# A change to a kernel

A Trainium2 kernel in raw Bass. Each change is traced through the code before it is run; then its result is given, and at the end why.

## The inputs

From the reference program:

~~~python
kernel_name = 'mk_xattn_ffn_d2_seqx_r8_b74d92'
~~~

The reference program's inputs, by name, type and shape:

~~~text
x: float32 [8, 128, 128]
ctx_1024: float32 [8, 128, 128]
L0_xattn_Wq1: float32 [128, 512]
L0_xattn_Wk1: float32 [128, 512]
L0_xattn_Wv1: float32 [128, 512]
L0_xattn_Wq2: float32 [128, 512]
L0_xattn_Wk2: float32 [128, 512]
L0_xattn_Wv2: float32 [128, 512]
L0_xattn_alpha_attn: float32 []
L0_xattn_Wout: float32 [512, 128]
L0_xattn_bout: float32 [128]
L0_ffn_Wg: float32 [128, 8]
L0_ffn_We: float32 [128, 128]
L0_ffn_be: float32 [128]
L1_xattn_Wq: float32 [128, 512]
L1_xattn_Wk: float32 [128, 512]
L1_xattn_Wv: float32 [128, 512]
L1_xattn_Wo: float32 [512, 128]
L1_xattn_bo: float32 [128]
L1_ffn_router_w: float32 [8, 128]
L1_ffn_W1: float32 [8, 128, 512]
L1_ffn_b1: float32 [8, 512]
L1_ffn_W2: float32 [8, 512, 128]
L1_ffn_b2: float32 [8, 128]
~~~

## The kernel

This version passes the check below. Parts that the changes do not touch are left out, as marked.

~~~python
from contextlib import ExitStack
import concourse.bass as bass
from concourse import mybir
ALU = mybir.AluOpType
ACT = mybir.ActivationFunctionType
AX = mybir.AxisListType
F32 = mybir.dt.float32
BF16 = mybir.dt.bfloat16
I32 = mybir.dt.int32
U32 = mybir.dt.uint32
F16 = mybir.dt.float16
EPS = 1e-5
def two_layers(nc, x, ctx_1024, L0_xattn_Wq1, L0_xattn_Wk1, L0_xattn_Wv1, L0_xattn_Wq2, L0_xattn_Wk2,
               L0_xattn_Wv2, L0_xattn_alpha_attn, L0_xattn_Wout, L0_xattn_bout, L0_ffn_Wg, L0_ffn_We,
               L0_ffn_be, L1_xattn_Wq, L1_xattn_Wk, L1_xattn_Wv, L1_xattn_Wo, L1_xattn_bo,
               L1_ffn_router_w, L1_ffn_W1, L1_ffn_b1, L1_ffn_W2, L1_ffn_b2, out):
    NT, P, D = x.shape
    INNER = L0_xattn_Wq1.shape[1]
    DH = 64
    H = INNER // DH
    C = INNER // P
    E = L0_ffn_Wg.shape[1]
    FF = L1_ffn_W1.shape[2]
    FC = FF // P
    T = NT * P
    SCALE = float(DH) ** -0.5
    CAP0 = T // E
    CAP1 = -(-(T * 5) // (E * 4))
    REM = CAP1 - P
    GR = -(-(E - 1) * REM // P)
    ST = E - 1 + GR
    PER = P // REM
    FAR = 2048.0
    ROW = 2 * D
# ... lines 35 to 37 left out
    with ctx:
        def sb(name, shape, dt=F32):
            return ctx.enter_context(nc.sbuf_tensor(name, shape, dt))
        def sems(names):
            return [ctx.enter_context(nc.semaphore(n)) for n in names.split()]
        m0, m1, s_even, s_odd, t_even, t_odd, o_a, o_b = [
            ctx.enter_context(nc.psum_tensor(n, [P, 512], F32))
            for n in ("m0", "m1", "s_even", "s_odd", "t_even", "t_odd", "o_a", "o_b")]
        s_bank, t_bank = (s_even, s_odd), (t_even, t_odd)
        def chunks(bank):
            return bank[:, :].rearrange("p (c n) -> p c n", c=C)
        ident = sb("ident", [P, P])
        ones = sb("ones", [P, P], BF16)
        before = sb("before", [P, P], BF16)
# ... lines 52 to 120 left out
        pick_id = sb("pick_id", [P, NT, 2, E], F16)
        at_rank = sb("at_rank", [P, NT, CAP1], F16)
        g_idx = sb("g_idx", [P, ST], U32)
        s_idx = sb("s_idx", [P, ST], U32)
# ... lines 125 to 135 left out
        rows_dram = nc.dram_tensor("rows_dram", [T, ROW], F32, kind="Internal").ap()
# ... lines 137 to 155 left out
        def half(n, par):
            return 2 * n - 1 + par
        def both(n):
            return 2 * n
# ... lines 160 to 170 left out
        pick_id_s, at_rank_s, idx_mm, g_idx_s, s_idx_s, rows_stored = sems(
            "pick_id_s at_rank_s idx_mm g_idx_s s_idx_s rows_stored")
# ... lines 173 to 179 left out
        def before_d1(k, c, d2_s, dl_s):
            return (dl_s, k - 1) if c else (d2_s, k)
# ... lines 182 to 185 left out
        ORDER = [5, 6, 7, 1, 2, 3, 4]
        GATHER_FOR = [[4], [8], [5], [6], [0, 7], [1], [2], [3]]
        GATHERS = [j for js in GATHER_FOR for j in js]
        ROWS_OF = {1: [4], 2: [5], 3: [6, 8], 4: [0], 5: [1], 6: [2], 7: [7, 3]}
        ROWS = [j for e in range(1, E) for j in ROWS_OF[e]]
        def rows_used(j):
            return (E - 1 - PER) * REM if j == E else P
        def experts_of(j):
            e0 = PER * (j - (E - 1))
            return slice(e0, min(e0 + PER, E - 1))
# ... lines 196 to 221 left out
            def next_tile(n):
                sp.wait_ge(n_xn, n)
                sp.wait_ge(xb_s, n)
                sp.dma_start(x_in[:, :], x[bass.ds(n, 1)].rearrange("a p d -> (a p) d")).then_inc(x_in_s, 16)
                sp.wait_ge(n_mm, n)
                sp.dma_start(ctx_in[:, :], ctx_1024[bass.ds(n, 1)].rearrange("a p d -> (a p) d")).then_inc(ctx_in_s, 16)
                sp.dma_start(w1[:, bass.ds(n, 1), :].rearrange("p a f -> p (a f)"),
                             w1_d[:, bass.ds(n, 1), :].rearrange("p a f -> p (a f)")).then_inc(w1_in, 16)
                sp.dma_start(w2[:, bass.ds(n, 1), :, :].rearrange("p a c n -> p (a c) n"),
                             w2_d[:, bass.ds(n, 1), :, :].rearrange("p a c n -> p (a c) n")).then_inc(w2_in, 16)
# ... lines 232 to 252 left out
        def _(pool):
# ... lines 254 to 256 left out
            nc.gpsimd.memset(eps_col[:, :], EPS).then_inc(const_s, 1)
            pool.wait_ge(const_s, 4)
            nc.gpsimd.affine_select(out=ident[:, :], in_=ident[:, :], compare_op=ALU.not_equal, fill=1.0, base=0,
                                    pattern=[[-1, P]], channel_multiplier=1).then_inc(const_s, 1)
            def rstd(mv, r, mv_s, r_s, n):
                pool.wait_ge(mv_s, both(n))
                nc.gpsimd.tensor_tensor(r[:, 0:1], mv[:, 1:2], eps_col[:, :], ALU.add).then_inc(r_s, 1)
                pool.wait_ge(r_s, both(n) - 1)
                nc.gpsimd.tensor_tensor(r[:, 1:2], r[:, 0:1], minus_half[:, :], ALU.pow).then_inc(r_s, 1)
            def residual(k):
                pool.wait_ge(x_in_s, 16 * (k + 1))
                nc.gpsimd.tensor_tensor(xb[:, :], x_in[:, :], bout_b[:, :], ALU.add).then_inc(xb_s, 1)
            rstd(mv_n, rstd_n, n_mv, n_rstd, 1)
            pool.dma_start(alpha[:, 0:1], L0_xattn_alpha_attn.rearrange("(a b) -> a b", a=1).broadcast_to([P, 1])).then_inc(alpha_in, 16)
            nc.gpsimd.affine_select(out=before[:, :], in_=ones[:, :], compare_op=ALU.is_gt, fill=0.0, base=0,
                                    pattern=[[1, P]], channel_multiplier=-1).then_inc(const_s, 1)
            nc.gpsimd.memset(pick_sum[:, :], 0.0).then_inc(const_s, 1)
            for e in range(E):
                nc.gpsimd.memset(first_first[:, e:e + 1], float(E - e)).then_inc(const_s, 1)
            pool.wait_ge(bout_in, 16)
            residual(0)
            def count_choice(n):
                pool.wait_ge(loc_mm, n)
                nc.gpsimd.tensor_tensor(pick_sum[:, :], pick_sum[:, :], pick[:, :], ALU.add).then_inc(pick_sum_s, 1)
            def x2_and_bias(n, c):
                pool.wait_ge(x2_s, n)
                if c:
                    pool.wait_ge(x3_s, n - 1)
                nc.gpsimd.tensor_tensor(xb2[:, :], x2[:, :], bo_b[:, :], ALU.add).then_inc(xb2_s, 1)
            def move_vl(n, c):
                pool.wait_ge(vl_sb, n)
                if c:
                    pool.wait_ge(ob_mm, n - 1)
                nc.gpsimd.tensor_tensor(pool_carrier[:, :], eps_col[:, :], eps_col[:, :], ALU.add)
                nc.gpsimd.tensor_copy(vl[:, :, :], vl_next[:, :, :]).then_inc(vl_moved, 1)
            def step(k, b, c, nxt):
# ... lines 293 to 302 left out
                if b:
                    x2_and_bias(nB, c)
                if c:
                    pool.wait_ge(x3_s, nC)
                    nc.gpsimd.tensor_copy(rows_all[:, bass.ds(k - 2, 1), D:2 * D].rearrange("p a d -> p (a d)"),
                                          x3[:, :]).then_inc(x3_all_s, 1)
                    pool.wait_ge(c_h, nC)
                    nc.gpsimd.tensor_copy(rows_all[:, bass.ds(k - 2, 1), 0:D].rearrange("p a d -> p (a d)"),
                                          h_c[:, :]).then_inc(h_all_s, 1)
                    pool.wait_ge(ct_sb, nC)
                    nc.gpsimd.tensor_copy(ht_all[:, bass.ts(k - 2, P)], h_ct[:, :]).then_inc(ht_all_s, 1)
                rstd(mv_b, rstd_b, b_mv, b_rstd, nA)
                if nxt:
                    pool.wait_ge(x1_s, nA)
                    residual(k + 1)
            step(0, False, False, True)
            nc.gpsimd.iota(token[:, 0, :], [[P, NT]], base=0, channel_multiplier=1,
                           allow_small_or_imprecise_dtypes=True).then_inc(const_s, 1)
            nc.gpsimd.iota(token[:, 1, :], [[P, NT]], base=-int(FAR), channel_multiplier=1,
                           allow_small_or_imprecise_dtypes=True).then_inc(const_s, 1)
            nc.gpsimd.iota(ranks_of[:, :], [[1, CAP1]], base=0, channel_multiplier=0,
                           allow_small_or_imprecise_dtypes=True).then_inc(const_s, 1)
            nc.gpsimd.memset(minus_one[:, :], -1.0)
            nc.gpsimd.memset(pick_id[:, :, :, :], 0.0).then_inc(const_s, 1)
            pool.wait_ge(stage_b_in, 96)
            step(1, True, False, True)
            with pool.Fori(2, NT - 1) as k:
                step(k, True, True, True)
            step(NT - 1, True, True, False)
            rstd(mv_2, rstd_2, b2_mv, b2_rstd, NT)
            pool.wait_ge(b2_rstd, both(NT))
            nc.gpsimd.tensor_tensor(minus_r2[:, :], rstd_2[:, 1:2], minus_one[:, :], ALU.mult).then_inc(b2_rstd, 1)
            rstd(mv_c, rstd_c, c_mv, c_rstd, NT - 1)
            move_vl(NT, True)
            x2_and_bias(NT, True)
            pool.wait_ge(w2_in, 16 * (NT + 1))
            pool.wait_ge(x3_all_s, NT - 2)
            for t in range(4):
                nc.gpsimd.tensor_tensor(b20_x[:, t, :], rows_all[:, t, D:2 * D], b20_b[:, :], ALU.add).then_inc(b20_x_s, 1)
            rstd(mv_c, rstd_c, c_mv, c_rstd, NT)
            pool.wait_ge(x3_s, NT)
            for t in range(4, NT):
                nc.gpsimd.tensor_tensor(b20_x[:, t, :], rows_all[:, t, D:2 * D], b20_b[:, :], ALU.add).then_inc(b20_x_s, 1)
            pool.wait_ge(rows_stored, 16 * NT)
            pool.wait_ge(g_idx_s, 1)
            for j in GATHERS:
                nc.gpsimd.indirect_dma_start(
                    out=xg[:, j, :], out_offset=None,
                    in_=rows_dram, in_offset=bass.IndirectOffsetOnAxis(ap=g_idx[:, j:j + 1], axis=0),
                    bounds_check=T - 1, oob_is_err=False).then_inc(xg_in[j], 16)
            pool.wait_ge(acc_out, 32)
            pool.wait_ge(s_idx_s, 1)
            for i, j in enumerate(ROWS):
                w = rows_used(j)
                pool.wait_ge(yr_sb, i + 1)
                nc.gpsimd.indirect_dma_start(
                    out=out.rearrange("t p d -> (t p) d"),
                    out_offset=bass.IndirectOffsetOnAxis(ap=s_idx[0:w, j:j + 1], axis=0),
                    in_=y_rows[0:w, j, :], in_offset=None, bounds_check=T - 1, oob_is_err=False).then_inc(out_s, 16)
            pool.wait_ge(out_s, 16 * ST)
        @block.scalar
        def _(act):
            act.dma_start(ctx_in[:, :], ctx_1024[0]).then_inc(ctx_in_s, 16)
            act.dma_start(bout_b[:, :], L0_xattn_bout.rearrange("(a d) -> a d", a=1).broadcast_to([P, D])).then_inc(bout_in, 16)
            act.dma_start(rw_rows[:, :], L1_ffn_router_w).then_inc(small_in, 16)
            act.dma_start(b1_rows[:, :], L1_ffn_b1.rearrange("e (c p) -> (e c) p", p=P)).then_inc(small_in, 16)
            act.dma_start(b2_rows[:, :], L1_ffn_b2).then_inc(small_in, 16)
            def out_of_psum(dst, src, mm, done, n):
                act.wait_ge(mm, n)
                nc.scalar.copy(dst, src).then_inc(done, 1)
            def queries(dst, src, mm, done, n):
                act.wait_ge(mm, n)
                nc.scalar.activation(dst, src, ACT.Copy, scale=-SCALE).then_inc(done, 1)
            def exp_half(par, low_s, tmm_before, n_before, done, n, by=-1.0):
                act.wait_ge(low_s, half(n, par))
                if not (isinstance(n_before, int) and n_before == 0):
                    act.wait_ge(tmm_before, half(n_before, par))
                for c in range(C):
                    last = nc.scalar.activation(probs[:, par, c, :], chunks(s_bank[par])[:, c, :], ACT.Exp,
                                                bias=low[:, par, c:c + 1], scale=by, accum_out=wsum[:, par, c:c + 1])
                last.then_inc(done, 1)
            def turned(par, tmm, tsb, n):
                act.wait_ge(tmm, half(n, par))
                nc.scalar.copy(probs_t[:, par, :, :], chunks(t_bank[par])).then_inc(tsb[par], 1)
            def by_head(bank):
                return bank[:, :].rearrange("p (h d) -> p h d", h=H)
            def gate_exp(n):
                act.wait_ge(g_less, n)
                nc.scalar.activation(lg[:, 1, :], lg[:, 0, :], ACT.Exp, accum_out=gate[:, 1:2]).then_inc(g_exp, 1)
            def step(k, b, c, nxt):
                nA, nB, nC = k + 1, k, k - 1
                if c:
                    turned(0, dl_tmm, dl_tsb, nC)
                if b:
                    out_of_psum(h_bt[:, :], o_b[:, 0:P], bt_mm, bt_sb, nB)
                if b:
                    queries(q1[:, :, :], chunks(m1), q1_mm, q1_sb, nA)
                    out_of_psum(v1[:, :, :], by_head(m0), v1_mm, v1_sb, nA)
                exp_half(0, d1_low, *before_d1(k, c, d2_tmm, dl_tmm), d1_exp, nA)
                exp_half(1, d1_low, *before_d1(k, c, d2_tmm, dl_tmm), d1_exp, nA)
                if b:
                    gate_exp(nB)
                    act.wait_ge(vl_moved, nB)
                out_of_psum(vl_next[:, :, :], by_head(m0), vl_mm, vl_sb, nA)
                if c:
                    out_of_psum(att_bt[:, :, :], chunks(o_b), ob_mm, ob_sb, nC)
                exp_half(0, d2_low, d1_tmm, nA, d2_exp, nA)
                turned(0, d1_tmm, d1_tsb, nA)
                if b:
                    out_of_psum(h_2t[:, :], o_b[:, 3 * P:4 * P], b2t_mm, b2t_sb, nB)
                turned(1, d1_tmm, d1_tsb, nA)
                exp_half(1, d2_low, d1_tmm, nA, d2_exp, nA)
                if b:
                    queries(ql[:, :, :], chunks(m0), ql_mm, ql_sb, nB)
                if c:
                    out_of_psum(h_ct[:, :], o_b[:, 0:P], ct_mm, ct_sb, nC)
                turned(0, d2_tmm, d2_tsb, nA)
                turned(1, d2_tmm, d2_tsb, nA)
                if c:
                    out_of_psum(lg_all[:, bass.ds(k - 2, 1), :].rearrange("p a e -> p (a e)"), o_b[:, P:P + E], cl_mm, cl_s, nC)
                if b:
                    exp_half(0, dl_low, d2_tmm, nA, dl_exp, nB)
                out_of_psum(att_at[:, :, :], chunks(o_a), oa_mm, oa_sb, nA)
                if b:
                    exp_half(1, dl_low, d2_tmm, nA, dl_exp, nB)
            queries(q2[:, :, :], chunks(m0), q2_mm, q2_sb, 1)
            act.wait_ge(alpha_in, 16)
            nc.scalar.activation(alpha[:, 1:2], alpha[:, 0:1], ACT.Exp, scale=-1.0).then_inc(alpha_exp, 1)
            step(0, False, False, True)
            step(1, True, False, True)
            with act.Fori(2, NT - 1) as k:
                step(k, True, True, True)
            step(NT - 1, True, True, False)
            def hidden0(u):
                c, t0, t1, bank = HID0[u]
                w = (t1 - t0) * P
                at = c * P if bank is m1 and t0 == NT - 1 else 0
                act.wait_ge(hid0_mm, u + 1 if t0 < NT - 1 else len(HID0))
                nc.scalar.activation(hid0[:, c, t0 * P:t1 * P], bank[:, at:at + w], ACT.Relu,
                                     bias=b1_t[:, c:c + 1]).then_inc(hid0_sb, 1)
            def token_exp(r, t0, t1):
                act.wait_ge(f_less, r)
                nc.scalar.activation(r_exp[:, t0:t1, :], r_less[:, t0:t1, :], ACT.Exp).then_inc(f_exp, 1)
# ... lines 446 to 453 left out
            out_of_psum(prob_row[:, 4 * P:G0 * P], s_odd[:, 0:(G0 - 4) * P], row_mm, row_sb, 2)
            out_of_psum(att_bt[:, :, :], chunks(o_b), ob_mm, ob_sb, NT - 1)
            out_of_psum(h_2t[:, :], t_even[:, 0:P], b2t_mm, b2t_sb, NT)
            hidden0(2)
            for c in range(0, C, 2):
                act.wait_ge(ql_mm, NT)
                nc.scalar.activation(ql[:, c:c + 2, :], chunks(m0)[:, c:c + 2, :], ACT.Copy, scale=-SCALE).then_inc(ql_sb, 1)
            exp_half(0, dl_low, dl_tmm, NT - 1, dl_exp, NT, minus_r2[:, :])
            exp_half(1, dl_low, dl_tmm, NT - 1, dl_exp, NT, minus_r2[:, :])
# ... lines 463 to 467 left out
            hidden0(4)
            out_of_psum(att_bt[:, :, :], chunks(o_b), ob_mm, ob_sb, NT)
            out_of_psum(prob_row[:, G0 * P:(NT - 1) * P], m1[:, 0:P], row_mm, row_sb, 3)
            hidden0(5)
# ... lines 472 to 479 left out
            def gathered(g):
                act.wait_ge(xgt_mm, g + 1)
                for i, j in enumerate(GATHER_FOR[g]):
                    src = t_odd[:, i * P:i * P + rows_used(j)]
                    if j < E - 1:
                        last = nc.scalar.copy(xg_t[:, j, 0:P], src)
                    else:
                        last = nc.scalar.copy(xg_t[:, experts_of(j), P:CAP1], src.rearrange("p (e r) -> p e r", r=REM))
                last.then_inc(xgt_sb, 1)
            def hidden(e):
                x = ORDER[e - 1]
                act.wait_ge(hid_mm, 2 * (e - 1) + 1)
                for c in range(2):
                    last = nc.scalar.activation(hid[:, e % 2, c, :], (m0, s_even)[e % 2][:, c * CAP1:(c + 1) * CAP1],
                                                ACT.Relu, bias=b1_t[:, x * FC + c:x * FC + c + 1])
                last.then_inc(hid_sb_act, 1)
            def expert_out(e):
                x = ORDER[e - 1]
                act.wait_ge(yt_mm, e)
                nc.scalar.activation(y_t[:, x - 1, :], t_even[:, 0:P], ACT.Identity, bias=b2_t[:, x:x + 1])
                nc.scalar.activation(y_last[:, x - 1, :], t_even[:, P:CAP1], ACT.Identity,
                                     bias=b2_t[:, x:x + 1]).then_inc(yt_sb, 1)
            gathered(0)
# ... lines 503 to 510 left out
        def _(dve):
            V = nc.vector
            def stats(src, stat, mv, mv_s, n):
                V.bn_stats(stat[:, :], src).then_inc(mv_s, 1)
                dve.wait_ge(mv_s, both(n) - 1)
                V.tensor_copy(carrier[:, :], stat[:, 0:1])
                V.bn_aggr(mv[:, :], stat[:, :]).then_inc(mv_s, 1)
            def normed(dst, src, mv, r, r_s, done, n):
                dve.wait_ge(r_s, both(n))
                V.tensor_scalar(dst, src, mv[:, 0:1], r[:, 1:2], ALU.subtract, ALU.mult).then_inc(done, 1)
            def copy(dst, src, mm, done, n):
                dve.wait_ge(mm, n)
                V.tensor_copy(dst, src).then_inc(done, 1)
            def lowest_half(par, mm, low_s, exp_before, n_before, n):
                dve.wait_ge(mm, n)
                if not (isinstance(n_before, int) and n_before == 0):
                    dve.wait_ge(exp_before, half(n_before, par))
                V.tensor_reduce(low[:, par, :], chunks(s_bank[par]), AX.X, ALU.min).then_inc(low_s, 1)
            def lowest(mm, low_s, exp_before, n_before, n):
                for par in range(2):
                    lowest_half(par, mm, low_s, exp_before, n_before, n)
            def divide(par, exp_s, rec, done, n, by):
                dve.wait_ge(exp_s, half(n, par))
                V.reciprocal(rsum[:, par, :], wsum[:, par, :]).then_inc(rec, 1)
                dve.wait_ge(rec, half(n, par))
                V.scalar_tensor_tensor(out=probs[:, par, :, :], in0=probs[:, par, :, :], scalar=by,
                                       in1=rsum[:, par, :].unsqueeze(2).broadcast_to([P, C, P]),
                                       op0=ALU.mult, op1=ALU.mult).then_inc(done, 1)
# ... lines 539 to 543 left out
            dve.wait_ge(alpha_exp, 1)
            V.tensor_scalar(alpha[:, 1:2], alpha[:, 1:2], 1.0, None, ALU.add).then_inc(alpha_s, 1)
            dve.wait_ge(alpha_s, 1)
            V.reciprocal(alpha[:, 2:3], alpha[:, 1:2]).then_inc(alpha_s, 1)
            dve.wait_ge(alpha_s, 2)
            V.tensor_scalar(alpha[:, 3:4], alpha[:, 2:3], -1.0, 1.0, ALU.mult, ALU.add).then_inc(alpha_s, 1)
            dve.wait_ge(rw_mm, 1)
            V.tensor_copy(rw_t[:, :], o_a[:, 0:E]).then_inc(small_s, 1)
            V.tensor_copy(b1_t[:, :], o_a[:, 64:64 + E * FC]).then_inc(small_s, 1)
            V.tensor_copy(b2_t[:, :], o_a[:, 128:128 + E]).then_inc(small_s, 1)
            def turned_odd(tmm, tsb, n):
                dve.wait_ge(tmm, both(n))
                V.tensor_copy(probs_t[:, 1, :, :], chunks(t_odd)).then_inc(tsb[1], 1)
            def by_head(bank):
                return bank[:, :].rearrange("p (h d) -> p h d", h=H)
            def centred(dst, src, mv, mv_s, done, n):
                dve.wait_ge(mv_s, both(n))
                V.tensor_scalar(dst, src, mv[:, 0:1], None, ALU.subtract).then_inc(done, 1)
            def gate_choice(n, y):
                dve.wait_ge(y_mm, n)
# ... lines 564 to 567 left out
                V.scalar_tensor_tensor(out=ybe[:, :], in0=y[:, 0:D], scalar=rstd_b[:, 1:2], in1=be_b[:, :],
                                       op0=ALU.mult, op1=ALU.add).then_inc(y_s, 1)
                dve.wait_ge(g_less, n)
                V.scalar_tensor_tensor(out=lg[:, 2, :], in0=lg[:, 0, :], scalar=0.0, in1=first_first[:, :],
# ... lines 572 to 575 left out
                dve.wait_ge(pick_sum_s, n - 1)
                V.tensor_scalar(pick[:, :], lg[:, 2, :], gate[:, 3:4], None, ALU.is_equal).then_inc(g_pick, 1)
            def gate_result(n, earlier):
                dve.wait_ge(g_exp, n)
# ... lines 580 to 589 left out
                V.scalar_tensor_tensor(out=x2[:, :], in0=ybe[:, :], scalar=gate[:, 5:6], in1=x1[:, :],
                                       op0=ALU.mult, op1=ALU.add).then_inc(x2_s, 1)
                dve.wait_ge(x2_s, n)
                stats(x2[:, :], stat_2, mv_2, b2_mv, n)
            def per_tile(w, t0, t1):
                return w[:, t0:t1].unsqueeze(2).broadcast_to([P, t1 - t0, E])
            def per_expert(w, t0, t1):
                return w[:, :].unsqueeze(1).broadcast_to([P, t1 - t0, E])
            chain = [0]
            def done(ins, meanwhile=None, t=None):
                chain[0] += 1
                ins.then_inc(f_dve, 1)
                if t is not None:
                    meanwhile(t)
                dve.wait_ge(f_dve, chain[0])
            def prob_less(t0, t1):
                dve.wait_ge(cl_s, t1)
                done(V.tensor_reduce(r_max[:, t0:t1], lg_all[:, t0:t1, :], AX.X, ALU.max))
                V.tensor_tensor(r_less[:, t0:t1, :], lg_all[:, t0:t1, :], per_tile(r_max, t0, t1), ALU.subtract).then_inc(f_less, 1)
            def step(k, b, c, nxt):
# ... lines 610 to 618 left out
                if not b:
                    dve.wait_ge(q1_mm, nA)
                    V.tensor_scalar(q1[:, :, :], chunks(m1), -SCALE, None, ALU.mult).then_inc(q1_sb, 1)
                    copy(v1[:, :, :], by_head(m0), v1_mm, v1_sb, nA)
                copy(k2[:, :, :], chunks(m1), k2_mm, k2_sb, nA)
# ... lines 624 to 635 left out
                if c:
                    dve.wait_ge(x3_mm, nC)
                    dve.wait_ge(xb2_s, nC)
                    V.tensor_tensor(x3[:, :], m0[:, 0:D], xb2[:, :], ALU.add).then_inc(x3_s, 1)
                    dve.wait_ge(x3_s, nC)
                    stats(x3[:, :], stat_c, mv_c, c_mv, nC)
# ... lines 642 to 654 left out
                if nxt:
                    dve.wait_ge(q2_mm, k + 2)
                    V.tensor_scalar(q2[:, :, :], chunks(m0), -SCALE, None, ALU.mult).then_inc(q2_sb, 1)
                if not nxt:
                    prob_less(0, G0)
# ... lines 660 to 666 left out
                dve.wait_ge(xb_s, nA)
                V.tensor_tensor(x1[:, :], m0[:, 0:D], xb[:, :], ALU.add).then_inc(x1_s, 1)
                dve.wait_ge(x1_s, nA)
                stats(x1[:, :], stat_b, mv_b, b_mv, nA)
# ... lines 671 to 674 left out
            dve.wait_ge(const_s, 7 + E)
            step(0, False, False, True)
            dve.wait_ge(stage_b_in, 96)
            step(1, True, False, True)
            with dve.Fori(2, NT - 1) as k:
                step(k, True, True, True)
            step(NT - 1, True, True, False)
            def prob_sum(r, t0, t1):
                dve.wait_ge(f_exp, r)
                done(V.tensor_reduce(r_sum[:, t0:t1], r_exp[:, t0:t1, :], AX.X, ALU.add))
                V.reciprocal(r_prob[:, t0:t1], r_sum[:, t0:t1]).then_inc(f_prob, 1)
            def choice_marks(r, t0, t1):
                dve.wait_ge(f_less, r)
                done(V.tensor_scalar(r_tmp[:, t0:t1, :], r_less[:, t0:t1, :], 0.0, None, ALU.is_ge))
                done(V.tensor_tensor(r_mark[:, t0:t1, :], r_tmp[:, t0:t1, :], per_expert(first_first, t0, t1), ALU.mult))
            def choice_picks(t0, t1):
                done(V.tensor_reduce(r_first[:, t0:t1], r_mark[:, t0:t1, :], AX.X, ALU.max))
                V.tensor_tensor(r_pick[:, t0:t1, :], r_mark[:, t0:t1, :], per_tile(r_first, t0, t1), ALU.is_equal).then_inc(f_pick, 1)
            def choices(r, t0, t1):
                choice_marks(r, t0, t1)
                choice_picks(t0, t1)
            def pick_ids(r, t0, t1):
                dve.wait_ge(f_pick, r)
                for w in range(2):
                    V.tensor_tensor(pick_id[:, t0:t1, w, 0:E - 1], r_pick[:, t0:t1, 1:E],
                                    token[:, w, t0:t1].unsqueeze(2).broadcast_to([P, t1 - t0, E - 1]),
                                    ALU.mult).then_inc(pick_id_s, 1)
            def before_earlier(t):
                w = (t + 1) * P
                V.tensor_scalar(ahead[:, t, 0:w], prob_row[:, 0:w], r_prob[:, t:t + 1], None, ALU.is_lt)
            def before_later(t):
                if t < G0 - 1:
                    w = (t + 1) * P
                    V.tensor_scalar(ahead[:, t, w:G0 * P], prob_row[:, w:G0 * P], r_prob[:, t:t + 1], None, ALU.is_le)
            def later_row(t):
                V.tensor_tensor(ahead[:, 0:t, t * P:(t + 1) * P], prob_row[:, t * P:(t + 1) * P].unsqueeze(1).broadcast_to([P, t, P]),
                                r_prob[:, 0:t].unsqueeze(2).broadcast_to([P, t, P]), ALU.is_le).then_inc(ahead_s, 1)
            def tied(t):
                V.scalar_tensor_tensor(out=ties[:, t, :], in0=prob_row[:, t * P:(t + 1) * P], scalar=r_prob[:, t:t + 1],
                                       in1=before[:, :], op0=ALU.is_equal, op1=ALU.mult).then_inc(ahead_s, 1)
            def ranks_before(t):
                before_earlier(t)
                before_later(t)
                tied(t)
# ... lines 719 to 730 left out
            for par in range(2):
                dve.wait_ge(dl_mm, NT)
                V.tensor_reduce(low_last[:, par, :], chunks(s_bank[par]), AX.X, ALU.min).then_inc(low_last_s, 1)
                dve.wait_ge(low_last_s, par + 1)
                V.tensor_scalar(low[:, par, :], low_last[:, par, :], rstd_2[:, 1:2], None, ALU.mult).then_inc(dl_low, 1)
            dve.wait_ge(x3_mm, NT - 1)
            dve.wait_ge(xb2_s, NT - 1)
            V.tensor_tensor(rows_all[:, NT - 2, D:2 * D], o_a[:, 0:D], xb2[:, :], ALU.add).then_inc(x3_s, 1)
            dve.wait_ge(x3_s, NT - 1)
            stats(rows_all[:, NT - 2, D:2 * D], stat_c, mv_c, c_mv, NT - 1)
# ... lines 741 to 747 left out
            dve.wait_ge(cl_mm, NT - 1)
            done(V.tensor_reduce(r_max[:, G0:NT - 1], m1[:, 0:E], AX.X, ALU.max))
            V.tensor_scalar(r_less[:, G0, :], m1[:, 0:E], r_max[:, G0:NT - 1], None, ALU.subtract).then_inc(f_less, 1)
            choice_marks(2, G0, NT - 1)
            prob_sum(2, G0, NT - 1)
            choice_picks(G0, NT - 1)
            before_later(4)
            tied(4)
            ranks_before(5)
            dve.wait_ge(row_sb, 3)
            dve.wait_ge(f_prob, 2)
            before_earlier(G0)
            dve.wait_ge(x3_mm, NT)
            dve.wait_ge(xb2_s, NT)
            V.tensor_tensor(rows_all[:, NT - 1, D:2 * D], m0[:, 0:D], xb2[:, :], ALU.add).then_inc(x3_s, 1)
            dve.wait_ge(x3_s, NT)
            stats(rows_all[:, NT - 1, D:2 * D], stat_c, mv_c, c_mv, NT)
            centred(h_c[:, :], rows_all[:, NT - 1, D:2 * D], mv_c, c_mv, c_h, NT)
            tied(G0)
            later_row(G0)
            dve.wait_ge(cl_mm, NT)
            done(V.tensor_reduce(r_max[:, NT - 1:NT], t_odd[:, 0:E], AX.X, ALU.max))
            dve.wait_ge(c_rstd, both(NT))
            V.tensor_scalar(r_less[:, NT - 1, :], t_odd[:, 0:E], r_max[:, NT - 1:NT], rstd_c[:, 1:2], ALU.subtract,
                            ALU.mult).then_inc(f_less, 1)
            normed(rows_all[:, NT - 1, 0:D], rows_all[:, NT - 1, D:2 * D], mv_c, rstd_c, c_rstd, h_all_s, NT)
            prob_sum(3, NT - 1, NT)
            choice_marks(3, NT - 1, NT)
            choice_picks(NT - 1, NT)
            dve.wait_ge(f_prob, 3)
            V.tensor_scalar(ahead[:, NT - 1, 0:T - P], prob_row[:, 0:T - P], r_prob[:, NT - 1:NT], None, ALU.is_lt)
            dve.wait_ge(row_sb, 4)
            V.tensor_scalar(ahead[:, NT - 1, T - P:T], prob_row[:, T - P:T], r_prob[:, NT - 1:NT], None, ALU.is_lt)
            tied(NT - 1)
            later_row(NT - 1)
            pick_ids(1, 0, G0)
            pick_ids(2, G0, NT - 1)
            pick_ids(3, NT - 1, NT)
            dve.wait_ge(rank_mm, 1)
            done(V.tensor_tensor(r_tmp[:, :, :], o_a[:, 0:NT * E].rearrange("p (t e) -> p t e", t=NT),
                                 r_pick[:, :, :], ALU.mult))
            done(V.tensor_reduce(r_pos[:, :], r_tmp[:, :, :], AX.X, ALU.add))
            for t in range(NT):
                V.tensor_scalar(at_rank[:, t, :], ranks_of[:, :], r_pos[:, t:t + 1], None, ALU.is_equal).then_inc(at_rank_s, 1)
            dve.wait_ge(idx_mm, 1)
            V.tensor_copy(g_idx[:, :], o_b[:, 0:ST]).then_inc(g_idx_s, 1)
            V.tensor_scalar(s_idx[:, :], o_b[:, ST:2 * ST], FAR, None, ALU.add).then_inc(s_idx_s, 1)
            dve.wait_ge(b20_x_s, NT)
            for g in range(2):
                dve.wait_ge(y0_mm, g + 1)
                V.tensor_tensor(acc[:, 4 * g:4 * g + 4, :], chunks((s_even, m1)[g]), b20_x[:, 4 * g:4 * g + 4, :],
                                ALU.add).then_inc(acc_s, 1)
            def hidden(e):
                x = ORDER[e - 1]
                dve.wait_ge(hid_mm, 2 * (e - 1) + 2)
                for c in range(2):
                    last = V.tensor_scalar(hid[:, e % 2, 2 + c, :], (m1, s_odd)[e % 2][:, c * CAP1:(c + 1) * CAP1],
                                           b1_t[:, x * FC + 2 + c:x * FC + 3 + c], 0.0, ALU.add, ALU.max)
                last.then_inc(hid_sb_dve, 1)
            def rows_out(e):
                for j in ROWS_OF[e]:
                    i, w = ROWS.index(j), rows_used(j)
                    dve.wait_ge(yr_mm, i + 1)
                    bank = m0 if j == 3 else (o_a, o_b, o_a)[2 if j == 2 else 1 if j == E - 1 else i % 2]
                    V.tensor_tensor(y_rows[0:w, j, :], bank[0:w, 0:D], xg[0:w, j, D:2 * D], ALU.add).then_inc(yr_sb, 1)
            for e in range(1, E):
                hidden(e)
                if e > 2:
                    rows_out(e - 2)
                if e == E - 2:
                    dve.wait_ge(b27_in, 32)
                    for j, r0, r1, bias in ((2, 0, P, b26_b), (E - 1, 2 * REM, 3 * REM, b26_b),
                                            (3, 0, P, b27_b), (E - 1, 3 * REM, P, b27_b)):
                        dve.wait_ge(xg_in[j], 16)
                        V.tensor_tensor(xg[r0:r1, j, D:2 * D], xg[r0:r1, j, D:2 * D], bias[r0:r1, :],
                                        ALU.add).then_inc(b27_x_s, 1)
            dve.wait_ge(b27_x_s, 4)
            rows_out(E - 2)
            rows_out(E - 1)
        @block.tensor
        def _(pe):
            mm = nc.tensor.matmul
            turn = nc.tensor.transpose
            xn_t, c_t = xc_t[:, 0, :], xc_t[:, 1, :]
            def project(bank, w, src, done):
                for c in range(C):
                    last = mm(chunks(bank)[:, c, :], w[:, c * P:(c + 1) * P], src, start=True, stop=True)
                last.then_inc(done, 1)
            def project_rows(bank, w, src, done):
                mm(bank[:, :], src, w[:, :], start=True, stop=True).then_inc(done, 1)
            def scores(q, kk, done):
                for c in range(C):
                    for par in range(2):
                        rows = slice(par * DH, (par + 1) * DH)
                        last = mm(chunks(s_bank[par])[:, c, :], q[rows, c, :], kk[rows, c, :], start=True, stop=True)
                last.then_inc(done, 1)
            def turn_half(par, w, done, n):
                pe.wait_ge(w, half(n, par))
                for c in range(C):
                    last = turn(chunks(t_bank[par])[:, c, :], probs[:, par, c, :], ident[:, :])
                last.then_inc(done, 1)
            def turn_probs(w, copied_before, n_before, done, n):
                for par in range(2):
                    if copied_before is not None:
                        pe.wait_ge(copied_before[par], n_before)
                    turn_half(par, w, done, n)
            def weigh(bank, v, copied, n, fresh, done):
                for par in range(2):
                    pe.wait_ge(copied[par], n)
                for c in range(C):
                    for par in range(2):
                        last = mm(chunks(bank)[par * DH:(par + 1) * DH, c, :], v[:, 2 * c + par, :], probs_t[:, par, c, :],
                                  start=(fresh and c == 0), stop=(done is not None), skip_group_check=True)
                if done is not None:
                    last.then_inc(done, 1)
            def both_copied(tsb, n):
                pe.wait_ge(tsb[0], n)
                pe.wait_ge(tsb[1], n)
            def join_heads(bank, att_t, w, done):
                for c in range(C):
                    last = mm(bank[:, 0:D], att_t[:, c, :], w[:, c, :], start=(c == 0), stop=(c == C - 1))
                last.then_inc(done, 1)
            def turn_next(n):
                pe.wait_ge(ctx_in_s, 16 * n)
                turn(chunks(t_odd)[:, 1, :], ctx_in[:, :], ident[:, :])
                pe.wait_ge(n_xn, n)
                turn(chunks(t_odd)[:, 0, :], xn[:, :], ident[:, :]).then_inc(n_mm, 1)
            def keep_awake(bank, times):
                for _ in range(times):
                    mm(bank[:, :], ones[:, :], ones[:, :].unsqueeze(1).broadcast_to([P, 4, P]), start=True, stop=True)
# ... lines 878 to 885 left out
            def loaded(k, at, s, n=16):
                if isinstance(k, int) and k == at:
                    pe.wait_ge(s, n)
            def step(k, b, c, nxt):
# ... lines 890 to 901 left out
                if b:
                    pe.wait_ge(b_h, nB)
                    turn(o_b[:, 0:P], h_b[:, :], ident[:, :]).then_inc(bt_mm, 1)
                    pe.wait_ge(x1_s, nB)
                loaded(k, 0, wv1_in)
                project_rows(m0, wv1, xn_t, v1_mm)
                if b:
                    loaded(k, 1, stage_b_in, 96)
                    pe.wait_ge(bt_sb, nB)
                    mm(o_b[:, P:P + D + E], h_bt[:, :], we_wg[:, :], start=True, stop=True).then_inc(y_mm, 1)
                loaded(k, 0, wk2_in)
                pe.wait_ge(q1_sb, nA)
# ... lines 914 to 918 left out
                pe.wait_ge(v1_sb, nA)
                project_rows(m0, wv, c_t, vl_mm)
                if b:
                    if not c:
                        pe.wait_ge(const_s, 7)
                    count_choices(nB)
                if c:
                    pe.wait_ge(y_s, nB)
                    pe.wait_ge(vl_moved, nC)
                    weigh(o_b, vl, dl_tsb, nC, True, ob_mm)
                pe.wait_ge(k2_sb, nA)
                pe.wait_ge(d1_exp, both(nA))
# ... lines 931 to 938 left out
                if c:
                    pe.wait_ge(ob_sb, nC)
                    pe.wait_ge(vl_sb, nA)
                    join_heads(m0, att_bt, wo, x3_mm)
                    pe.wait_ge(dl_tsb[1], nC)
                elif b:
                    pe.wait_ge(d2_tsb[1], nB)
                turn_half(1, d1_w, d1_tmm, nA)
                if b:
                    pe.wait_ge(b2_h, nB)
                    turn(o_b[:, 3 * P:4 * P], h_2[:, :], ident[:, :]).then_inc(b2t_mm, 1)
                loaded(k, 0, late_a_in, 32)
                pe.wait_ge(v2_sb, nA)
# ... lines 952 to 972 left out
                if c:
                    pe.wait_ge(c_h, nC)
                    turn(o_b[:, 0:P], h_c[:, :], ident[:, :]).then_inc(ct_mm, 1)
                turn_half(0, d2_w, d2_tmm, nA)
                if nxt:
                    pe.wait_ge(n_sb, k + 2)
                turn_half(1, d2_w, d2_tmm, nA)
                if c:
                    pe.wait_ge(ct_sb, nC)
                    mm(o_b[:, P:P + E], h_ct[:, :], rw_t[:, :], start=True, stop=True).then_inc(cl_mm, 1)
                if nxt:
                    if not b:
# ... lines 985 to 996 left out
            def first_projections():
                pe.wait_ge(n_sb, 1)
                pe.wait_ge(wq2_in, 16)
                project(m0, wq2, c_t, q2_mm)
                pe.wait_ge(wk1_in, 16)
                project(m1, wk1, xn_t, k1_mm)
            def count_choices(n, out=o_a[:, 0:E]):
                pe.wait_ge(g_pick, n)
                mm(out, before[:, :], pick[:, :], start=True, stop=False)
                pe.wait_ge(pick_sum_s, n - 1)
                mm(out, ones[:, :], pick_sum[:, :], start=False, stop=True).then_inc(loc_mm, 1)
            keep_awake(s_even, 3)
            first_projections()
# ... lines 1010 to 1012 left out
            turn(o_a[:, 128:128 + E], b2_rows[:, :], ident[0:E, 0:E]).then_inc(rw_mm, 1)
            step(0, False, False, True)
            step(1, True, False, True)
            with pe.Fori(2, NT - 1) as k:
                step(k, True, True, True)
            step(NT - 1, True, True, False)
            def hidden0(u):
                c, t0, t1, bank = HID0[u]
                w = (t1 - t0) * P
                at = c * P if bank is m1 and t0 == NT - 1 else 0
                mm(bank[:, at:at + w], w1[:, 0, c * P:(c + 1) * P], ht_all[:, t0 * P:t1 * P],
                   start=True, stop=True).then_inc(hid0_mm, 1)
            def probability_row(bank, t0, t1):
                for t in range(t0, t1):
                    last = turn(chunks(bank)[:, t - t0, :], r_prob[:, t:t + 1].broadcast_to([P, P]), ident[:, :])
                last.then_inc(row_mm, 1)
            def ranks(t, n, start=False, stop=False):
                return mm(o_a[:, n * E:(n + 1) * E], ahead[:, t, n * P:(n + 1) * P], r_pick[:, t, :],
                          start=start, stop=stop, skip_group_check=True)
            def tied(t, stop=False):
                return mm(o_a[:, t * E:(t + 1) * E], ties[:, t, :], r_pick[:, t, :],
                          start=False, stop=stop, skip_group_check=True)
            def out0(t, bank, done=None, chunks_of=range(FC)):
                for c in chunks_of:
                    last = mm(chunks(bank)[:, t % 4, :], hid0[:, c, t * P:(t + 1) * P], w2[:, 0, c, :],
                              start=(c == 0), stop=(c == FC - 1))
                if done is not None:
                    last.then_inc(done, 1)
            def ranks_of_tile(t):
                pe.wait_ge(ahead_s, t + 1)
                for n in range(G0):
                    ranks(t, n, start=(t == 0 and n == 0))
                tied(t)
            def ranks_of_later(t):
                pe.wait_ge(ahead_s, G0 + 2 * (t - G0) + 1)
                for n in range(t + 1):
                    ranks(t, n)
                tied(t)
                pe.wait_ge(ahead_s, G0 + 2 * (t - G0) + 2)
                for n in range(t):
                    last = ranks(n, t, stop=(t == NT - 1 and n == t - 1))
                return last
# ... lines 1055 to 1076 left out
            pe.wait_ge(vl_moved, NT - 1)
            weigh(o_b, vl, dl_tsb, NT - 1, True, ob_mm)
            pe.wait_ge(row_sb, 2)
            hidden0(2)
# ... lines 1081 to 1083 left out
            pe.wait_ge(x1_s, NT)
            project(m0, wq, h_2t[:, :], ql_mm)
            pe.wait_ge(ob_sb, NT - 1)
            pe.wait_ge(g_kept, NT)
# ... lines 1088 to 1102 left out
            ranks_of_tile(2)
            keep_awake(m0, 4)
            turn_half(0, dl_w, dl_tmm, NT)
            pe.wait_ge(c_h, NT - 1)
            turn(m1[:, P:2 * P], rows_all[:, NT - 2, 0:D], ident[:, :]).then_inc(ct_mm, 1)
            keep_awake(m0, 3)
            turn_half(1, dl_w, dl_tmm, NT)
            pe.wait_ge(ct_sb, NT - 1)
            mm(m1[:, 0:E], ht_all[:, (NT - 2) * P:(NT - 1) * P], rw_t[:, :], start=True, stop=True).then_inc(cl_mm, 1)
            hidden0(4)
            pe.wait_ge(vl_moved, NT)
            pe.wait_ge(hid0_sb, 4)
            weigh(o_b, vl, dl_tsb, NT, True, ob_mm)
            pe.wait_ge(f_prob, 2)
            probability_row(m1, G0, NT - 1)
            pe.wait_ge(dl_exp, both(NT))
            hidden0(5)
            pe.wait_ge(ob_sb, NT)
            pe.wait_ge(hid0_sb, 5)
            join_heads(m0, att_bt, wo, x3_mm)
            hidden0(6)
            pe.wait_ge(row_sb, 3)
            hidden0(7)
            ranks_of_tile(3)
            both_copied(dl_tsb, NT)
            pe.wait_ge(c_h, NT)
            turn(t_even[:, 0:P], h_c[:, :], ident[:, :]).then_inc(ct_mm, 1)
            ranks_of_tile(4)
            ranks_of_tile(5)
            pe.wait_ge(ct_sb, NT)
            mm(t_odd[:, 0:E], h_ct[:, :], rw_t[:, :], start=True, stop=True).then_inc(cl_mm, 1)
            pe.wait_ge(w2_in, 16 * (NT + 1))
            pe.wait_ge(hid0_sb, 8)
            out0(0, s_even)
            pe.wait_ge(h_all_s, NT - 1)
            turn(t_even[:, 0:P], rows_all[:, NT - 1, 0:D], ident[:, :]).then_inc(ct_mm, 1)
            out0(1, s_even, chunks_of=range(2))
            pe.wait_ge(f_prob, 3)
            pe.wait_ge(ct_sb, NT + 1)
            probability_row(t_even, NT - 1, NT)
            for u in range(8, 12):
                hidden0(u)
            out0(1, s_even, chunks_of=range(2, FC))
            pe.wait_ge(f_pick, 2)
            ranks_of_later(G0)
            pe.wait_ge(f_pick, 3)
            ranks_of_later(NT - 1).then_inc(rank_mm, 1)
            out0(2, s_even)
            pe.wait_ge(hid0_sb, 12)
            ids = o_b[:, 0:2 * ST].rearrange("p (w j) -> p w j", w=2)
            pe.wait_ge(const_s, 11 + E)
            pe.wait_ge(pick_id_s, 6)
            for half_of in (range(0, NT // 2), range(NT // 2, NT)):
                for t in half_of:
                    pe.wait_ge(at_rank_s, t + 1)
                    mm(ids[:, :, 0:E - 1], at_rank[:, t, 0:P], pick_id[:, t, :, 0:E - 1],
                       start=(t == 0), stop=(t == NT - 1), skip_group_check=True)
                for t in half_of:
                    for k in range(PER):
                        last = mm(ids[k * REM:(k + 1) * REM, :, E - 1:ST], at_rank[:, t, P:CAP1],
                                  pick_id[:, t, :, :].rearrange("p w (g k) -> p w g k", g=GR)[:, :, :, k],
                                  start=False, stop=(t == NT - 1), skip_group_check=True)
            last.then_inc(idx_mm, 1)
            out0(3, s_even, y0_mm)
            out0(4, m1)
            out0(5, m1)
            out0(6, m1)
            pe.wait_ge(row_sb, 4)
            pe.wait_ge(f_less, 3)
            def gathered(g):
                if g:
                    pe.wait_ge(xgt_sb, g)
                for i, j in enumerate(GATHER_FOR[g]):
                    pe.wait_ge(xg_in[j], 16)
                    w = rows_used(j)
                    last = turn(t_odd[:, i * P:i * P + w], xg[0:w, j, 0:D], ident[0:w, 0:w])
                last.then_inc(xgt_mm, 1)
            def hidden_first(t0, t1):
                for g in range(2):
                    for c in range(2):
                        f = 2 * g + c
                        last = mm((s_even, s_odd)[g][:, c * CAP1 + t0:c * CAP1 + t1], w1[:, ORDER[0], f * P:(f + 1) * P],
                                  xg_t[:, ORDER[0] - 1, t0:t1], start=True, stop=True)
                    if t1 == CAP1:
                        last.then_inc(hid_mm, 1)
            def hidden(e):
                pe.wait_ge(xgt_sb, e + 1)
                for g in range(2):
                    if e > 2:
                        pe.wait_ge((hid_sb_act, hid_sb_dve)[g], e - 2)
                    bank = ((m0, m1), (s_even, s_odd))[e % 2][g]
                    for c in range(2):
                        f = 2 * g + c
                        last = mm(bank[:, c * CAP1:(c + 1) * CAP1], w1[:, ORDER[e - 1], f * P:(f + 1) * P],
                                  xg_t[:, ORDER[e - 1] - 1, :], start=True, stop=True)
                    last.then_inc(hid_mm, 1)
            def expert_out(e):
                pe.wait_ge(hid_sb_act, e)
                pe.wait_ge(hid_sb_dve, e)
                if e > 1:
                    pe.wait_ge(yt_sb, e - 1)
                for c in range(FC):
                    last = mm(t_even[:, 0:CAP1], w2[:, ORDER[e - 1], c, :], hid[:, e % 2, c, :],
                              start=(c == 0), stop=(c == FC - 1))
                last.then_inc(yt_mm, 1)
            def rows(e):
                for j in ROWS_OF[e]:
                    i, w = ROWS.index(j), rows_used(j)
                    pe.wait_ge(yt_sb, e)
                    if i >= 2:
                        pe.wait_ge(yr_sb, i - 1)
                    src = y_t[:, j, :] if j < E - 1 else y_last[:, experts_of(j), :].rearrange("p e r -> p (e r)")
                    turn((o_a, o_b)[i % 2][0:w, 0:D], src, ident[:, :]).then_inc(yr_mm, 1)
            gathered(0)
            pe.wait_ge(acc_s, 1)
            pe.wait_ge(s_idx_s, 1)
            out0(NT - 1, m1, chunks_of=range(2))
            pe.wait_ge(xgt_sb, 1)
# ... lines 1221 to 1224 left out
            pe.wait_ge(xgt_sb, 2)
            hidden_first(P, CAP1)
            gathered(2)
            keep_awake(t_even, 2)
# ... lines 1229 to 1236 left out
            def straight_rows(out, e, t0, t1):
                for c in range(FC):
                    last = mm(out, hid[:, e % 2, c, t0:t1], w2[:, ORDER[e - 1], c, :], start=(c == 0), stop=(c == FC - 1))
                return last
# ... lines 1241 to 1244 left out
            pe.wait_ge(yr_sb, ROWS.index(2))
            turn(o_b[0:2 * REM, 0:D], y_last[:, 0:2, :].rearrange("p e r -> p (e r)"), ident[:, :])
            straight_rows(o_b[2 * REM:3 * REM, 0:D], E - 2, P, CAP1)
            pe.wait_ge(hid_sb_act, E - 1)
            pe.wait_ge(hid_sb_dve, E - 1)
            straight_rows(o_b[3 * REM:P, 0:D], E - 1, P, CAP1).then_inc(yr_mm, 1)
            straight_rows(m0[:, 0:D], E - 1, 0, P).then_inc(yr_mm, 1)
_INS = ['x', 'ctx_1024', 'L0_xattn_Wq1', 'L0_xattn_Wk1', 'L0_xattn_Wv1', 'L0_xattn_Wq2', 'L0_xattn_Wk2', 'L0_xattn_Wv2',
        'L0_xattn_alpha_attn', 'L0_xattn_Wout', 'L0_xattn_bout', 'L0_ffn_Wg', 'L0_ffn_We', 'L0_ffn_be', 'L1_xattn_Wq',
        'L1_xattn_Wk', 'L1_xattn_Wv', 'L1_xattn_Wo', 'L1_xattn_bo', 'L1_ffn_router_w', 'L1_ffn_W1', 'L1_ffn_b1',
        'L1_ffn_W2', 'L1_ffn_b2']
_OUTS = [((8, 128, 128), 'float32')]
def kernel(**inputs):
# ... lines 1258 to 1260 left out
    from concourse.bass_utils import run_bass_kernel_spmd as _run
    nc = _bacc.Bacc("TRN2", target_bir_lowering=False, num_devices=1)
    arrays, args = {}, []
    for name in _INS:
# ... lines 1265 to 1268 left out
        args.append(nc.dram_tensor(f"in_{name}_dram", a.shape, _mybir.dt.from_np(a.dtype), kind="ExternalInput").ap())
    for i, (shape, dtype) in enumerate(_OUTS):
        dt = _mybir.dt.from_np(_np.dtype(dtype))
        args.append(nc.dram_tensor(f"out_{i}_dram", shape, dt, kind="ExternalOutput").ap())
# ... lines 1273 to 1277 left out
~~~

## The check

Each version is built for the chip and then run in the instruction-level simulator with its race detector on. The run must end, and the outputs must be finite and agree with the reference within bounds. A version can fail by a data race, a semaphore race, a deadlock, NaN or inf, wrong values, a read of memory that it has not written, or a refusal by the build. The simulator fills memory that was never written with NaN and refuses most reads of bytes that still belong to an earlier tile.

## Change 1, to the kernel above

~~~diff
--- before.py
+++ after.py
@@ -345,7 +345,9 @@
                 nc.gpsimd.tensor_tensor(b20_x[:, t, :], rows_all[:, t, D:2 * D], b20_b[:, :], ALU.add).then_inc(b20_x_s, 1)
             pool.wait_ge(rows_stored, 16 * NT)
             pool.wait_ge(g_idx_s, 1)
-            for j in GATHERS:
+            for i, j in enumerate(GATHERS):
+                if i == 1:
+                    pool.wait_ge(g_idx_s, 2)
                 nc.gpsimd.indirect_dma_start(
                     out=xg[:, j, :], out_offset=None,
                     in_=rows_dram, in_offset=bass.IndirectOffsetOnAxis(ap=g_idx[:, j:j + 1], axis=0),
@@ -790,8 +792,11 @@
             for t in range(NT):
                 V.tensor_scalar(at_rank[:, t, :], ranks_of[:, :], r_pos[:, t:t + 1], None, ALU.is_equal).then_inc(at_rank_s, 1)
             dve.wait_ge(idx_mm, 1)
-            V.tensor_copy(g_idx[:, :], o_b[:, 0:ST]).then_inc(g_idx_s, 1)
-            V.tensor_scalar(s_idx[:, :], o_b[:, ST:2 * ST], FAR, None, ALU.add).then_inc(s_idx_s, 1)
+            V.tensor_copy(g_idx[:, 0:E - 1], o_b[:, 0:E - 1]).then_inc(g_idx_s, 1)
+            dve.wait_ge(idx_mm, 2)
+            V.tensor_copy(g_idx[:, E - 1:ST], m0[:, 0:GR]).then_inc(g_idx_s, 1)
+            V.tensor_scalar(s_idx[:, 0:E - 1], o_b[:, E - 1:2 * (E - 1)], FAR, None, ALU.add)
+            V.tensor_scalar(s_idx[:, E - 1:ST], m0[:, GR:2 * GR], FAR, None, ALU.add).then_inc(s_idx_s, 1)
             dve.wait_ge(b20_x_s, NT)
             for g in range(2):
                 dve.wait_ge(y0_mm, g + 1)
@@ -1149,19 +1154,20 @@
             ranks_of_later(NT - 1).then_inc(rank_mm, 1)
             out0(2, s_even)
             pe.wait_ge(hid0_sb, 12)
-            ids = o_b[:, 0:2 * ST].rearrange("p (w j) -> p w j", w=2)
+            ids = o_b[:, 0:2 * (E - 1)].rearrange("p (w j) -> p w j", w=2)
+            ids_rem = m0[:, 0:2 * GR].rearrange("p (w j) -> p w j", w=2)
             pe.wait_ge(const_s, 11 + E)
             pe.wait_ge(pick_id_s, 6)
-            for half_of in (range(0, NT // 2), range(NT // 2, NT)):
-                for t in half_of:
-                    pe.wait_ge(at_rank_s, t + 1)
-                    mm(ids[:, :, 0:E - 1], at_rank[:, t, 0:P], pick_id[:, t, :, 0:E - 1],
-                       start=(t == 0), stop=(t == NT - 1), skip_group_check=True)
-                for t in half_of:
-                    for k in range(PER):
-                        last = mm(ids[k * REM:(k + 1) * REM, :, E - 1:ST], at_rank[:, t, P:CAP1],
-                                  pick_id[:, t, :, :].rearrange("p w (g k) -> p w g k", g=GR)[:, :, :, k],
-                                  start=False, stop=(t == NT - 1), skip_group_check=True)
+            for t in range(NT):
+                pe.wait_ge(at_rank_s, t + 1)
+                last = mm(ids, at_rank[:, t, 0:P], pick_id[:, t, :, 0:E - 1],
+                          start=(t == 0), stop=(t == NT - 1), skip_group_check=True)
+            last.then_inc(idx_mm, 1)
+            for t in range(NT):
+                for k in range(PER):
+                    last = mm(ids_rem[k * REM:(k + 1) * REM, :, :], at_rank[:, t, P:CAP1],
+                              pick_id[:, t, :, :].rearrange("p w (g k) -> p w g k", g=GR)[:, :, :, k],
+                              start=(t == 0), stop=(t == NT - 1), skip_group_check=True)
             last.then_inc(idx_mm, 1)
             out0(3, s_even, y0_mm)
             out0(4, m1)
~~~

### Trace

1. The hunks in order.
- Pool gather loop: gains an index `i` and, at `i == 1`, `pool.wait_ge(g_idx_s, 2)`. It touches `g_idx_s`, `g_idx` and `GATHERS`.
- DVE index copies: `g_idx` is written in two pieces, columns `0:E - 1` from `o_b` and `E - 1:ST` from `m0`. `s_idx` is split the same way. There is a new `dve.wait_ge(idx_mm, 2)`; `g_idx_s` now reaches 2 and `s_idx_s` still reaches 1.
- PE index matmuls: `ids` shrinks to `o_b[:, 0:2 * (E - 1)]`, and a new `ids_rem` sits in `m0[:, 0:2 * GR]`. The half-by-half interleaving becomes two full loops, each ending in an `idx_mm` increment. The remainder's `start` changes from False to `t == 0`.

2. Constants. `ORDER` has seven entries, so E = 8. NT = 8, P = 128 and T = 1024 give CAP1 = ceil(5120/32) = 160 and REM = 32. GR = ceil(7·32/128) = 2, ST = 9 and PER = 4. `ids` is `o_b[:, 0:14]` seen as [128, 2, 7]. `ids_rem` is `m0[:, 0:4]` seen as [128, 2, 2].

3. Shapes of the first loop. `mm(ids, at_rank[:, t, 0:P], pick_id[:, t, :, 0:E - 1], ...)` has a stationary operand of [128, 128], a moving operand of [128, 2, 7] and an output of [128, 2, 7]. All three agree, with 14 columns in one bank. t = 0 has start True, t = 1 to 6 accumulate, and t = 7 has stop True. No other start falls in `o_b` during that group.

4. Shapes of the second loop. The stationary operand `at_rank[:, t, P:CAP1]` is [128, 32]. `pick_id[:, t, :, :]` is [128, 2, 8], split as g = 2, k = 4; taking one k gives [128, 2, 2]. The output `ids_rem[k * REM:(k + 1) * REM, :, :]` is [32, 2, 2], starting at partition 0, 32, 64 or 96. Those are legal column-tile starts, and they are the same partitions as before.

5. Does `start=(t == 0)` for four values of k clear a sibling's bits? The Trainium skill's PSUM page says a first matmul clears the bank only over the 32-partition quadrants that it writes. At t = 0, k = 0 clears quadrant 0, k = 1 quadrant 1, and so on to k = 3. At t = 1 every k has start False and adds to its own quadrant. At t = 7 all four have stop. No quadrant gets a second start, so the sums are complete. The True at t = 0 is also necessary here, because `m0` holds set bits from older matmuls, and it is present.

6. Column mapping. Within `ids`, w = 0 is columns 0 to 6 and w = 1 is columns 7 to 13. DVE reads `o_b[:, 0:E - 1]` (0:7) for `g_idx`, and `o_b[:, E - 1:2 * (E - 1)]` (7:14) plus FAR for `s_idx`. In `m0`, w = 0 is 0:2 and w = 1 is 2:4; DVE reads `m0[:, 0:GR]` and `m0[:, GR:2 * GR]`. The destinations are columns 7:9 in both tensors. For k = 3, g = 1 the moving column is expert column 7, which the memset of `pick_id` left at 0, so partitions 96 to 127 of column 8 give index 0 for the gather. The scatter of j = 8 uses only `rows_used(8)` = 3·32 = 96 rows. The values match the former layout.

7. Is `m0` free when the remainder matmuls write it? Among its printed late users are:
- `keep_awake(m0, ...)` and `join_heads(m0, att_bt, wo, x3_mm)` on PE, which are earlier in the same queue.
- DVE's `V.tensor_tensor(rows_all[:, NT - 1, D:2 * D], m0[:, 0:D], ...)`.
- Possibly some `HID0` units, whose banks are not printed.

The DVE read comes before every `at_rank` write. The first new loop has already waited for `at_rank_s` up to 8, so DVE has finished everything up to there. All ACT reads of `hid0` banks are behind `pe.wait_ge(hid0_sb, 12)`. The `ql` copies from `m0` precede `exp_half(..., NT, ...)` and the `hidden0(4)` reads in ACT's strict FIFO, so the same wait covers them. ACT lines 472 to 479 are left out, yet anything there ahead of the last `hidden0` is covered too.

8. Who writes `m0` next, and could that overtake DVE's reads? After `last.then_inc(idx_mm, 1)` PE runs `out0(3, s_even, y0_mm)`, then `out0(4)` to `out0(6)` in `m1`, then `gathered(0)` in `t_odd`. None of these is `m0`. Next comes `pe.wait_ge(s_idx_s, 1)`. That increment is on the last of the four DVE instructions, the one reading `m0[:, GR:2 * GR]`. DVE is a strict FIFO, so both `m0` reads and the un-incremented `s_idx[:, 0:E - 1]` write are behind it. `hidden(2)`, the first printed later writer of `m0`, follows that wait. The left-out lines 1221 to 1224 and 1229 to 1236 also come after it.

9. Bank collisions. While DVE copies `o_b[:, 0:7]` after `idx_mm` reaches 1, PE is writing `m0`, a different bank. DVE touches `m0` only after `idx_mm` = 2, when PE has moved to `s_even` and `m1`. DVE returns to `o_b` for `s_idx` while PE is in `s_even`, `m1` or `t_odd`. The next PE write of `o_b` is in `rows`, behind `s_idx_s`. ACT during this time deals with `t_odd` in `gathered(0)`. No bank is shared by two engines at once.

10. The split gather. `GATHERS` flattens to [4, 8, 5, 6, 0, 7, 1, 2, 3].
- Trip i = 0: j = 4 reads `g_idx[:, 4:5]`, written by the first copy (columns 0 to 6) and guarded by `g_idx_s` ≥ 1.
- Trip i = 1: j = 8 reads column 8, behind the new wait for 2.
- Trip i = 4: j = 0 needs nothing new.
- Trip i = 5: j = 7 reads column 7, already covered.
- Trip i = 8: j = 3 is covered.

Could DVE's write of columns 7:9 race with the DMA reading column 4? They are disjoint bytes on each partition.

11. Scatter. `pool.wait_ge(s_idx_s, 1)` follows all gathers. Is one increment enough for two writes? The first write has none, but the second, later in DVE's FIFO, carries it. The two writes touch disjoint columns, and neither reads the other's result, so no same-engine hazard arises.

12. Deadlock. PE needs `at_rank_s` 8 for `idx_mm` = 1 and nothing more from DVE for `idx_mm` = 2. DVE's `dve.wait_ge(idx_mm, 2)` is therefore met by PE's own progress. Pool's wait for 2 depends on DVE, which at that point waits only for PE. PE's `gathered(0)` needs `xg_in[4]`, issued at trip 0. No cycle forms. Both changed counters, `idx_mm` and `g_idx_s`, have one incrementing engine each, so no wait can be met by a foreign increment.

13. Removed waits. The old loops held only `at_rank_s` waits. The new first loop keeps all eight, and the second loop reads `at_rank` for t = 0 to 7 after the eighth. `pick_id_s` 6 and `const_s` 11 + E remain in front.

14. Operand legality. DVE reads fp32 PSUM with a single PSUM input and writes U32 in SBUF, as before. Every start of these DVE operands is 4-byte aligned. Pool touches no PSUM.

15. Weighing. The riskiest new access is the write of `m0[:, 0:4]` and its reads by DVE. It is closed in front by `pe.wait_ge(hid0_sb, 12)` and `pe.wait_ge(at_rank_s, t + 1)`, and behind by `pe.wait_ge(s_idx_s, 1)`. What remains is an unseen user of `m0` or of the changed semaphores in the left-out lines. The forecast is a pass.

Verdict before the run: it passes the check (chance of passing: 91 in 100).

### Result

The version passed the check.

## Why change 1 passed

A near version failed with a data race:

~~~text
PsumBankConflict: PSUM bank conflict (core 0): DVE READ(o_b) and the earlier PE WRITE(o_b) both use PSUM bank 7, partitions 0-31, and nothing orders them: the earlier instruction is PE instruction #1091 and engine DVE is only synchronized with PE instructions through #1062.
Prior Instruction I-2397 :  PE Matmult out=[dt.float32@o_b_set+7:[[512, 32], [9, 2], [1, 2]]] in=[dt.float16@pick_id_set+112:[[128, 128], [4, 4]], dt.float16@at_rank_set+1248:[[1280, 128], [1, 32]]] start_tensor_calc=False stop_tensor_calc=True tile_size=(128, 32) tile_position=(0, 0) 
[cut]
~~~

From that version to this one:

~~~diff
--- before.py
+++ after.py
@@ -795,6 +795,7 @@
             V.tensor_copy(g_idx[:, 0:E - 1], o_b[:, 0:E - 1]).then_inc(g_idx_s, 1)
             dve.wait_ge(idx_mm, 2)
-            V.tensor_copy(g_idx[:, E - 1:ST], o_b[:, E - 1:ST]).then_inc(g_idx_s, 1)
-            V.tensor_scalar(s_idx[:, :], o_b[:, ST:2 * ST], FAR, None, ALU.add).then_inc(s_idx_s, 1)
+            V.tensor_copy(g_idx[:, E - 1:ST], m0[:, 0:GR]).then_inc(g_idx_s, 1)
+            V.tensor_scalar(s_idx[:, 0:E - 1], o_b[:, E - 1:2 * (E - 1)], FAR, None, ALU.add)
+            V.tensor_scalar(s_idx[:, E - 1:ST], m0[:, GR:2 * GR], FAR, None, ALU.add).then_inc(s_idx_s, 1)
             dve.wait_ge(b20_x_s, NT)
             for g in range(2):
@@ -1154,17 +1155,18 @@
             out0(2, s_even)
             pe.wait_ge(hid0_sb, 12)
-            ids = o_b[:, 0:2 * ST].rearrange("p (w j) -> p w j", w=2)
+            ids = o_b[:, 0:2 * (E - 1)].rearrange("p (w j) -> p w j", w=2)
+            ids_rem = m0[:, 0:2 * GR].rearrange("p (w j) -> p w j", w=2)
             pe.wait_ge(const_s, 11 + E)
             pe.wait_ge(pick_id_s, 6)
             for t in range(NT):
                 pe.wait_ge(at_rank_s, t + 1)
-                last = mm(ids[:, :, 0:E - 1], at_rank[:, t, 0:P], pick_id[:, t, :, 0:E - 1],
+                last = mm(ids, at_rank[:, t, 0:P], pick_id[:, t, :, 0:E - 1],
                           start=(t == 0), stop=(t == NT - 1), skip_group_check=True)
             last.then_inc(idx_mm, 1)
             for t in range(NT):
                 for k in range(PER):
-                    last = mm(ids[k * REM:(k + 1) * REM, :, E - 1:ST], at_rank[:, t, P:CAP1],
+                    last = mm(ids_rem[k * REM:(k + 1) * REM, :, :], at_rank[:, t, P:CAP1],
                               pick_id[:, t, :, :].rearrange("p w (g k) -> p w g k", g=GR)[:, :, :, k],
-                              start=False, stop=(t == NT - 1), skip_group_check=True)
+                              start=(t == 0), stop=(t == NT - 1), skip_group_check=True)
             last.then_inc(idx_mm, 1)
             out0(3, s_even, y0_mm)
~~~

The risky place is the early read. After the first `last.then_inc(idx_mm, 1)`, DVE copies `o_b[:, 0:E - 1]` while PE is still running the 32 remainder matmuls. The passing version sends them to `ids_rem = m0[:, 0:2 * GR]`, another bank. DVE touches `m0` only after `dve.wait_ge(idx_mm, 2)`, and returns to `o_b` when PE has no write there until after `pe.wait_ge(s_idx_s, 1)`.

The near version wrote the remainder to `ids[k * REM:(k + 1) * REM, :, E - 1:ST]`, still in `o_b`. The message shows this: PE #1091 writes `o_b_set+7`, with `at_rank` offset 1248 = 7·160 + 128, so it is t = 7, k = 0. DVE is synchronized only through #1062. If that is the last matmul of the first loop, t = 7, k = 0 is the 29th after it, and 1062 + 29 = 1091. The DVE read is likely the first `g_idx` copy, which waits only for `idx_mm` 1. Its columns are disjoint from the written ones, but the bank and partitions 0-31 are shared.

The rule, in the message and in the Trainium skill's PSUM page, goes by bank and quadrant, not by address. The move also needs `start=(t == 0)`: each k clears only its own 32-partition quadrant of `m0`, where older matmuls may have left bits set.

The trace in hindsight. The forecast was right. Step 9 decided it: `o_b` is read while PE writes `m0`, a different bank. Steps 7 and 8 close `m0` before and after, and step 5 closes the accumulation bits. Recounting gives CAP1 = 160, 14 columns in `ids`, 4 in `ids_rem`, and gather order 4, 8, 5, 6, 0, 7, 1, 2, 3, as the trace has them. Steps 7, 8 and 15 rested partly on left-out lines, namely the `HID0` banks and the code after `pe.wait_ge(xgt_sb, 1)`. The pass settles in the simulator that no unseen user of `m0` conflicts. It settles nothing about the chip, which was not run.

To carry over. When a PSUM result is released in two parts so that another engine can read the first part early, check that the matmuls still running write a different bank (or quadrant), since disjoint columns do not help. In the new bank, check the first `start` per quadrant and the waits before and after its use.
